# A change to a kernel

A Trainium2 kernel in Tile for eight cores. Each change is traced through the code before it is run; then its result is given, and at the end why.

## The inputs

From the reference program:

~~~python
kernel_name = 'mk_adaln_d1_jaxref_r8_755656'
~~~

The reference program's inputs, by name, type and shape, before any split over the cores:

~~~text
L0_attn_x: bfloat16 [4, 1024, 128]
L0_attn_gamma1: bfloat16 [128]
L0_attn_beta1: bfloat16 [128]
L0_attn_wq: bfloat16 [128, 16, 8]
L0_attn_wk: bfloat16 [128, 16, 8]
L0_attn_wv: bfloat16 [128, 16, 8]
L0_attn_wo: bfloat16 [16, 8, 128]
L0_attn_w1: bfloat16 [128, 512]
L0_attn_b1: bfloat16 [512]
L0_attn_w2: bfloat16 [512, 128]
L0_attn_b2: bfloat16 [128]
L0_ffn_norm_scale: bfloat16 [128]
L0_ffn_w_router: bfloat16 [8, 128]
L0_ffn_w_up: bfloat16 [8, 704, 128]
L0_ffn_w_down: bfloat16 [8, 128, 352]
L0_c: bfloat16 [4, 128]
L0_wmod: bfloat16 [128, 768]
~~~

## The kernel

This version passes the check below.

~~~python
import concourse.bass as bass
import concourse.tile as tile
from concourse import mybir
from concourse.kernels.custom_comms.operand import get_peer_info
from concourse.libnrt import PhysicalAddress, logical_to_physical_core_id
from concourse.replica_groups import get_hbm_peer
F32 = mybir.dt.float32
I32 = mybir.dt.int32
BF = mybir.dt.bfloat16
ACT = mybir.ActivationFunctionType
ALU = mybir.AluOpType
ET = mybir.EngineType
GROUP = [list(range(8))]
AXY = ("core_a", "core_b", "hbm")
def input_shard_spec():
    return {
        "L0_attn_x": (("core_a", "core_b"), "hbm", None),
        "L0_c": (("core_a", "core_b"), None),
        "L0_ffn_w_up": (AXY, None, None),
        "L0_ffn_w_down": (AXY, None, None),
    }
def kernel(tc, ins, outs):
    nc = tc.nc
    out = outs[0]
    E, H, F, NE = 128, 352, 512, 8
    HM, HT = 256, H - 256
    DN = 5 * E
    WM, WW = DN + 2 * HM, DN + 2 * H
    from contextlib import ExitStack
    with ExitStack() as ctx:
        const = ctx.enter_context(tc.tile_pool(name="const", bufs=1))
        work = ctx.enter_context(tc.tile_pool(name="work", bufs=1))
        rot = ctx.enter_context(tc.tile_pool(name="rot", bufs=4))
        sp = ctx.enter_context(tc.tile_pool(name="sp", bufs=16))
        atp = ctx.enter_context(tc.tile_pool(name="atp", bufs=5))
        pf = ctx.enter_context(tc.tile_pool(name="pf", bufs=2, space=bass.MemoryType.PSUM))
        pg = ctx.enter_context(tc.tile_pool(name="pg", bufs=2, space=bass.MemoryType.PSUM))
        pv = ctx.enter_context(tc.tile_pool(name="pv", bufs=2, space=bass.MemoryType.PSUM))
        py = ctx.enter_context(tc.tile_pool(name="py", bufs=2, space=bass.MemoryType.PSUM))
        kvr = work.tile([128, 144], BF, name="kvr")
        wall = const.tile([128, NE, WM], BF, name="wall")
        wtail = const.tile([128, 2, NE, HT], BF, name="wtail")
        gath = [work.tile([128, 8, 2 * E], BF, name=f"gath{k}") for k in range(2)]
        cc = ctx.enter_context(tc.collective(
            replica_groups=GROUP, shared_outs=[kvr[:], wall[:], wtail[:], gath[0][:], gath[1][:]], sems=4))
        ctx.enter_context(tc.manual_schedule(engines={ET.PE, ET.Activation, ET.DVE, ET.Pool}))
        xt = const.tile([128, 4, E], BF, name="xt")
        nc.sync.dma_start(out=xt[:], in_=ins["L0_attn_x"][0].rearrange("(p j) e -> p j e", p=128))
        ccol = const.tile([128, 1], BF, name="ccol")
        nc.scalar.dma_start(out=ccol[:], in_=ins["L0_c"][:, :].rearrange("o e -> e o"))
        nc.scalar.preload_act_table(ACT.Gelu)
        wmod = const.tile([128, 768], BF, name="wmod")
        nc.sync.dma_start(out=wmod[:], in_=ins["L0_wmod"][:, :])
        vecs = const.tile([128, 7], BF, name="vecs")
        nc.sync.dma_start(out=vecs[:, 0:1], in_=ins["L0_attn_gamma1"][:].unsqueeze(1))
        nc.sync.dma_start(out=vecs[:, 1:2], in_=ins["L0_attn_beta1"][:].unsqueeze(1))
        nc.sync.dma_start(out=vecs[:, 2:3], in_=ins["L0_ffn_norm_scale"][:].unsqueeze(1))
        nu = const.tile([128, 2, 2, 128], BF, name="nu")
        nr = const.tile([96, 2, 128], BF, name="nr")
        upv = ins["L0_ffn_w_up"][0].rearrange("(k h) d -> h k d", k=2)
        nc.sync.dma_start(out=nu[:], in_=upv[0:256].rearrange("(p s) k d -> p k s d", s=2))
        nc.sync.dma_start(out=nr[:], in_=upv[256:352])
        wdn = const.tile([128, H], BF, name="wdn")
        nc.sync.dma_start(out=wdn[:], in_=ins["L0_ffn_w_down"][0])
        wdt = const.tile([128, 4, HT], BF, name="wdt")
        nc.sync.dma_start(out=wdt[:], in_=ins["L0_ffn_w_down"][0][:, HM:H].unsqueeze(1).broadcast_to([128, 4, HT]))
        wqkv = const.tile([128, 3, 128], BF, name="wqkv")
        nc.sync.dma_start(out=wqkv[:, 0, :], in_=ins["L0_attn_wk"][:, :, :].rearrange("e h d -> e (h d)"))
        nc.sync.dma_start(out=wqkv[:, 1, :], in_=ins["L0_attn_wv"][:, :, :].rearrange("e h d -> e (h d)"))
        nc.sync.dma_start(out=wqkv[:, 2, :], in_=ins["L0_attn_wq"][:, :, :].rearrange("e h d -> e (h d)"))
        wo = const.tile([128, E], BF, name="wo")
        nc.sync.dma_start(out=wo[:], in_=ins["L0_attn_wo"][:, :, :].rearrange("h d e -> (h d) e"))
        w1 = const.tile([128, F], BF, name="w1")
        nc.sync.dma_start(out=w1[:], in_=ins["L0_attn_w1"][:, :])
        nc.sync.dma_start(out=vecs[:, 3:7], in_=ins["L0_attn_b1"][:].rearrange("(k p) -> p k", p=128))
        w2 = const.tile([128, 4, E], BF, name="w2")
        nc.sync.dma_start(out=w2[:], in_=ins["L0_attn_w2"][:, :].rearrange("(k p) e -> p k e", p=128))
        b2 = const.tile([1, E], BF, name="b2")
        nc.sync.dma_start(out=b2[:], in_=ins["L0_attn_b2"][:].unsqueeze(0))
        wr = const.tile([8, 128], BF, name="wr")
        nc.sync.dma_start(out=wr[:], in_=ins["L0_ffn_w_router"][:, :])
        V, P, A, T = nc.vector, nc.gpsimd, nc.scalar, nc.tensor
        def identity(t):
            P.memset(t[:], 0.0)
            P.affine_select(out=t[:], in_=t[:], compare_op=ALU.not_equal, fill=1.0, base=0,
                            pattern=[[-1, 128]], channel_multiplier=1)
        def rsqrt(src, eps, n, name, scale=None):
            r = work.tile([128, n], F32, name=name)
            if scale is None:
                P.tensor_scalar(r[:], src, eps, None, ALU.add)
            else:
                P.tensor_scalar(r[:], src, scale, eps, ALU.mult, ALU.add)
            P.tensor_tensor(r[:], r[:], nhalf[:, 0:n], ALU.pow)
            return r
        def bn(src):
            st = rot.tile([128, 6], F32, name="bst")
            V.bn_stats(st[:], src)
            return st
        def tiles(g2):
            return (2 * g2, 2 * g2 + 1)
        def sl(g2):
            return slice(2 * g2, 2 * g2 + 2)
        def stats2(src, mv, g2):
            sts = [bn(src[:, j, :]) for j in tiles(g2)]
            for st, j in zip(sts, tiles(g2)):
                V.bn_aggr(mv[:, j, :], st[:])
        nhalf = const.tile([128, 4], F32, name="nhalf")
        P.memset(nhalf[:], -0.5)
        idb = const.tile([128, 128], BF, name="idb")
        identity(idb)
        vx = work.tile([128, 4, 129], BF, name="vx")
        P.memset(vx[:, :, 128:129], 1.0)
        ones = const.tile([1, 128], BF, name="ones")
        P.memset(ones[:], 1.0)
        two = const.tile([1, 128], BF, name="two")
        P.memset(two[:], 2.0)
        wown = const.tile([128, WW], BF, name="wown")
        bmask = const.tile([128, 128], F32, name="bmask")
        bm3 = bmask[:].rearrange("p (h d) -> p h d", d=8)
        sil = const.tile([128, 1], F32, name="sil")
        A.activation(sil[:], ccol[:], ACT.Tanh, scale=0.5)
        u = const.tile([128, 1], F32, name="u")
        uh = const.tile([128, 1], BF, name="uh")
        ul = const.tile([128, 1], BF, name="ul")
        mva = work.tile([128, 4, 2], F32, name="mva")
        mvb = work.tile([128, 4, 2], F32, name="mvb")
        st0, st1 = bn(xt[:, 0, :]), bn(xt[:, 1, :])
        V.bn_aggr(mva[:, 0, :], st0[:])
        V.scalar_tensor_tensor(u[:], sil[:], 1.0, ccol[:], ALU.add, ALU.mult)
        V.bn_aggr(mva[:, 1, :], st1[:])
        V.tensor_copy(uh[:], u[:])
        st2 = bn(xt[:, 2, :])
        V.tensor_tensor(ul[:], u[:], uh[:], ALU.subtract)
        st3 = bn(xt[:, 3, :])
        V.bn_aggr(mva[:, 2, :], st2[:])
        V.bn_aggr(mva[:, 3, :], st3[:])
        ras = [rsqrt(mva[:, sl(g2), 1], 4e-5, 2, f"ra{g2}", scale=4.0) for g2 in range(2)]
        P.memset(bmask[:], 1.0)
        P.affine_select(out=bm3, in_=bm3, compare_op=ALU.is_ge, fill=0.0, base=0,
                        pattern=[[-8, 16], [0, 8]], channel_multiplier=1)
        P.affine_select(out=bm3, in_=bm3, compare_op=ALU.is_ge, fill=0.0, base=7,
                        pattern=[[8, 16], [0, 8]], channel_multiplier=-1)
        uhb, ulb = uh[:].broadcast_to([128, 128]), ul[:].broadcast_to([128, 128])
        mod = const.tile([128, 6, 128], F32, name="mod")
        amul = const.tile([128, 2, 128], F32, name="amul")
        pm0 = pf.tile([128, 2, 128], F32, tag="f", name="pm0")
        pm0a = pv.tile([128, 128], F32, tag="m", name="pm0a")
        T.matmul(pm0a[:], ones[:], two[:], start=True, stop=False)
        T.matmul(pm0a[:], uhb, wmod[:, 128:256], start=False, stop=False)
        T.matmul(pm0a[:], ulb, wmod[:, 128:256], start=False, stop=True)
        T.matmul(pm0[:, 0, :], uhb, wmod[:, 0:128], start=True, stop=False)
        T.matmul(pm0[:, 0, :], ulb, wmod[:, 0:128], start=False, stop=True)
        A.activation(mod[:, 0, :], pm0[:, 0, :], ACT.Copy, scale=0.5)
        pm1 = pf.tile([128, 4, 128], F32, tag="f", name="pm1")
        T.matmul(pm1[:], uhb, wmod[:, 256:768], start=True, stop=False)
        T.matmul(pm1[:], ulb, wmod[:, 256:768], start=False, stop=True)
        A.activation(mod[:, 2:6, :], pm1[:], ACT.Copy, scale=0.5)
        sa, sb = mod[:, 0, :], mod[:, 3, :]
        vecf = const.tile([128, 7], F32, name="vecf")
        V.tensor_copy(vecf[:, 0:3], vecs[:, 0:3])
        gam, bet, nsc = vecf[:, 0:1], vecf[:, 1:2], vecf[:, 2:3]
        nsE = const.tile([128, 1], F32, name="nsE")
        V.tensor_scalar(nsE[:], nsc, E ** 0.5, None, ALU.mult)
        pw = pg.tile([128, 2 * H], BF, tag="m", name="pw")
        for k in range(2):
            for s in range(2):
                T.transpose(pw[:, (1 - k) * HM + 128 * s:(1 - k) * HM + 128 * s + 128], nu[:, k, s, :], idb[:])
            T.transpose(pw[:, 2 * HM + (1 - k) * HT:2 * HM + (2 - k) * HT], nr[:, k, :], idb[0:96, 0:96])
        A.activation(wown[:, DN:WW], pw[:], ACT.Copy, scale=nsE[:])
        pw2 = pv.tile([128, 5, 128], BF, tag="m", name="pw2")
        wdtf = wdt[:].rearrange("p a b -> p (a b)")
        for s in range(2):
            T.transpose(pw2[:, s, :], wdn[:, s:256:2], idb[:])
        for r in range(3):
            T.transpose(pw2[:, 2 + r, :], wdtf[:, 128 * r:128 * r + 128], idb[:])
        A.activation(wown[:, 0:DN], pw2[:].rearrange("p a b -> p (a b)"), ACT.Copy)
        h = work.tile([128, 4, E], F32, name="h")
        hn = work.tile([128, 4, E], BF, name="hn")
        l1T = work.tile([128, 4, 128], BF, name="l1T")
        kp = work.tile([128, 4, 128], BF, name="kp")
        def center(g2):
            ts = []
            for j in tiles(g2):
                t = rot.tile([128, E], F32, name="t1")
                V.scalar_tensor_tensor(t[:], xt[:, j, :], mva[:, j, 0:1], pm0a[:], ALU.subtract, ALU.mult)
                ts.append(t)
            return ts
        def make_h(g2, ts):
            for i, j in enumerate(tiles(g2)):
                V.scalar_tensor_tensor(h[:, j, :], ts[i][:], ras[g2][:, i:i + 1], sa, ALU.mult, ALU.add)
        t0 = center(0)
        make_h(0, t0)
        t1 = center(1)
        stats2(h, mvb, 0)
        make_h(1, t1)
        stats2(h, mvb, 1)
        rbs = [rsqrt(mvb[:, sl(g2), 1], 1e-6, 2, f"rb{g2}") for g2 in range(2)]
        pkvs = py.tile([128, 129], F32, tag="y", name="pkvs")
        def norm(dst, src, mv, r, g2):
            for i, j in enumerate(tiles(g2)):
                V.tensor_scalar(dst[:, j, :], src[:, j, :], mv[:, j, 0:1], r[:, i:i + 1], ALU.subtract, ALU.mult)
        def flip(dst, src, g2):
            pt = pf.tile([128, 2, 128], BF, tag="f", name="pt")
            for i, j in enumerate(tiles(g2)):
                T.transpose(pt[:, i, :], src[:, j, :], idb[:])
            V.tensor_scalar(dst[:, sl(g2), :], pt[:], gam, bet, ALU.mult, ALU.add)
        def kv(g2):
            pk = pv.tile([128, 2, 128], F32, tag="m", name="pk")
            pvv = pg.tile([128, 2, 128], F32, tag="m", name="pvv")
            for i, j in enumerate(tiles(g2)):
                T.matmul(pk[:, i, :], l1T[:, j, :], wqkv[:, 0, :], start=True, stop=True)
                T.matmul(pvv[:, i, :], l1T[:, j, :], wqkv[:, 1, :], start=True, stop=True)
            return pk, pvv
        def kv_out(g2, pkv):
            V.tensor_scalar(kp[:, sl(g2), :], pkv[0][:], 0.0, 0.001, ALU.max, ALU.add)
            A.activation(vx[:, sl(g2), 0:128], pkv[1][:], ACT.Copy)
        norm(hn, h, mvb, rbs[0], 0)
        flip(l1T, hn, 0)
        norm(hn, h, mvb, rbs[1], 1)
        pk0 = kv(0)
        kv_out(0, pk0)
        flip(l1T, hn, 1)
        pk1 = kv(1)
        for j in range(2):
            T.matmul(pkvs[:], kp[:, j, :], vx[:, j, :], start=(j == 0), stop=False)
        kv_out(1, pk1)
        for j in range(2, 4):
            T.matmul(pkvs[:], kp[:, j, :], vx[:, j, :], start=False, stop=(j == 3))
        kvm = work.tile([128, 144], BF, name="kvm")
        V.tensor_scalar(kvm[:, 128:144], bmask[:, 0:128:8], pkvs[:, 128:129], None, ALU.mult)
        V.tensor_tensor(kvm[:, 0:128], pkvs[:, 0:128], bmask[:], ALU.mult)
        for arm in tc.SwitchCoreId([ET.Pool], n=128):
            peer = get_hbm_peer(arm.pa)
            cc.remote_dma(kvr[:], kvm[:], remote_sem=cc.sems[0], pid=peer.peer_pid,
                          routing_id=peer.peer_routing_id, dma_engine_mask=peer.peer_dma_mask)
        cc.wait_inc(cc.sems[0], 16, acquire=[kvr[:]])
        winc = cc.remote_dma_broadcast_einops(wall[:], wown[:, 0:WM], remote_sem=cc.sems[1], repeat="R p f -> S p R f")
        winc += cc.remote_dma_broadcast_einops(wtail[:], wown[:, WM:WW].rearrange("p (k f) -> p k f", k=2),
                                               remote_sem=cc.sems[1], repeat="R p k f -> S p k R f")
        cc.wait_inc(cc.sems[1], winc, acquire=[wall[:], wtail[:]])
        P.memset(wall[0:32, 3:8:4, 4 * E:5 * E], 0.0)
        idf = const.tile([128, 128], F32, name="idf")
        identity(idf)
        qp = work.tile([128, 512], BF, name="qp")
        pns = [pf.tile([128, 2, 144], F32, tag="f", name="pn") for _ in range(2)]
        for g2 in range(2):
            pq = pg.tile([128, 256], F32, tag="m", name="pq")
            T.matmul(pq[:], wqkv[:, 2, :], l1T[:, sl(g2), :], start=True, stop=True)
            V.tensor_scalar(qp[:, 256 * g2:256 * g2 + 256], pq[:], 0.0, 0.001, ALU.max, ALU.add)
        for g2 in range(2):
            for k, w in enumerate((kvm, kvr)):
                for i, j in enumerate(tiles(g2)):
                    T.matmul(pns[g2][:, i, :], qp[:, 128 * j:128 * j + 128], w[:], start=(k == 0 and i == 0), stop=(k == 1),
                             skip_group_check=True)
        gmul = const.tile([128, 2, 128], F32, name="gmul")
        sgn = const.tile([128, 2, 128], F32, name="sgn")
        gv = mod[:, 2:6:3, :]
        V.tensor_scalar(sgn[:], gv, 0.0, 2.0, ALU.is_ge, ALU.mult)
        V.tensor_copy(vecf[:, 3:7], vecs[:, 3:7])
        V.tensor_scalar(sgn[:], sgn[:], -1.0, None, ALU.add)
        add1 = work.tile([128, 4, E], F32, name="add1")
        xa = work.tile([128, 4, E], F32, name="xa")
        mvc = work.tile([128, 4, 2], F32, name="mvc")
        mvd = work.tile([128, 4, 2], F32, name="mvd")
        att = work.tile([128, 4, 128], BF, name="att")
        attT = work.tile([128, 4, 128], BF, name="attT")
        an = work.tile([128, 4, E], BF, name="an")
        l2T = work.tile([128, 4, 128], BF, name="l2T")
        gT = work.tile([128, 4, 512], BF, name="gT")
        x2 = work.tile([128, 4, E], F32, name="x2")
        h2x = work.tile([128, 4, E + 2], F32, name="h2x")
        h2 = h2x[:, :, 0:E]
        P.memset(h2x[:, :, E:E + 1], (1e-6 * E) ** 0.5)
        xnT = work.tile([128, 512], BF, name="xnT")
        base = work.tile([128, 4, E], F32, name="base")
        HV = (0, 1)
        for g2 in HV:
            rden = rot.tile([128, 2, 16], F32, name="rden")
            V.reciprocal(rden[:], pns[g2][:, :, 128:144])
            V.tensor_tensor(
                att[:, sl(g2), :].rearrange("p a (h d) -> p a h d", d=8),
                pns[g2][:, :, 0:128].rearrange("p a (h d) -> p a h d", d=8),
                rden[:].unsqueeze(3).broadcast_to([128, 2, 16, 8]), ALU.mult)
        V.tensor_tensor(gmul[:], gv, sgn[:], ALU.mult)
        V.tensor_scalar(amul[:, 1, :], mod[:, 4, :], 1.0, None, ALU.add)
        gab, gbb = gmul[:, 0:1, :], gmul[:, 1:2, :]
        def keep_warm(n):
            dum = py.tile([128, 512], F32, tag="y", name="dum")
            for _ in range(n):
                T.matmul(dum[:], idb[:], w1[:], start=True, stop=True)
        def att_flip(g2):
            pat = pg.tile([128, 2, 128], BF, tag="m", name="pat")
            for i, j in enumerate(tiles(g2)):
                T.transpose(pat[:, i, :], att[:, j, :], idb[:])
            A.activation(attT[:, sl(g2), :], pat[:], ACT.Copy)
        def proj(g2):
            pa = pv.tile([128, 2, E], F32, tag="m", name="pa")
            for i, j in enumerate(tiles(g2)):
                T.matmul(pa[:, i, :], attT[:, j, :], wo[:], start=True, stop=True)
            return pa
        def add_on(g2, pa):
            V.tensor_tensor(add1[:, sl(g2), :], pa[:], h[:, sl(g2), :], ALU.add)
            stats2(add1, mvc, g2)
            return rsqrt(mvc[:, sl(g2), 1], 1e-6, 2, f"rc{g2}")
        att_flip(0)
        pa0 = proj(0)
        att_flip(1)
        pa1 = proj(1)
        rcs = [add_on(0, pa0)]
        V.scalar_tensor_tensor(gmul[:], gmul[:], 0.25, sgn[:], ALU.max, ALU.mult)
        rcs.append(add_on(1, pa1))
        keep_warm(4)
        for g2 in HV:
            P.tensor_tensor(xa[:, sl(g2), :], add1[:, sl(g2), :], gab.broadcast_to([128, 2, 128]), ALU.mult)
            P.tensor_tensor(xa[:, sl(g2), :], xa[:, sl(g2), :], xt[:, sl(g2), :], ALU.add)
        def up(g2, k):
            ph = (pg if k % 2 else pv).tile([128, 256], F32, tag="m", name="ph")
            T.matmul(ph[:], w1[:, 128 * k:128 * k + 128], l2T[:, sl(g2), :], start=True, stop=True)
            A.activation(gT[:, k, 256 * g2:256 * g2 + 256], ph[:], ACT.Gelu, bias=vecf[:, 3 + k:4 + k])
        def dn_bias():
            po = pf.tile([128, 2, E], F32, tag="f", name="po")
            for i in range(2):
                T.matmul(po[:, i, :], ones[:], b2[:], start=(i == 0), stop=False, skip_group_check=True)
            return po
        def dn(g2, k, po):
            for i, j in enumerate(tiles(g2)):
                T.matmul(po[:, i, :], gT[:, k, 128 * j:128 * j + 128], w2[:, k, :], start=False, stop=(k == 3),
                         skip_group_check=True)
        o2s = [work.tile([128, 2, E], F32, name=f"o2{g2}") for g2 in HV]
        norm(an, add1, mvc, rcs[0], 0)
        flip(l2T, an, 0)
        norm(an, add1, mvc, rcs[1], 1)
        for k in range(4):
            up(0, k)
        flip(l2T, an, 1)
        pwr = py.tile([128, 8], BF, tag="y", name="pwr")
        T.transpose(pwr[:], wr[:], idb[0:8, 0:8])
        wrT = const.tile([128, 8], F32, name="wrT")
        V.tensor_scalar(wrT[:], pwr[:], nsc, None, ALU.mult)
        po0 = dn_bias()
        for k in range(4):
            dn(0, k, po0)
            if k == 2:
                up(1, 0)
        A.activation(o2s[0][:], po0[:], ACT.Gelu)
        for k in range(1, 4):
            up(1, k)
        po1 = dn_bias()
        for k in range(4):
            dn(1, k, po1)
        keep_warm(6)
        A.activation(o2s[1][:], po1[:], ACT.Gelu)
        warm = const.tile([1, 1], F32, name="warm")
        A.activation(warm[:], o2s[1][0:1, 0, 0:1], ACT.Silu)
        def make_x2(g2):
            o2 = o2s[g2]
            V.tensor_tensor(o2[:], o2[:], gab.broadcast_to([128, 2, 128]), ALU.mult)
            V.tensor_tensor(x2[:, sl(g2), :], o2[:], xa[:, sl(g2), :], ALU.add)
            stats2(x2, mvd, g2)
        def center2(g2):
            ts = []
            for j in tiles(g2):
                t = rot.tile([128, E], F32, name="t2")
                V.scalar_tensor_tensor(t[:], x2[:, j, :], mvd[:, j, 0:1], amul[:, 1, :], ALU.subtract, ALU.mult)
                ts.append(t)
            return ts
        def make_h2(g2, rd, ts):
            for i, j in enumerate(tiles(g2)):
                V.scalar_tensor_tensor(h2[:, j, :], ts[i][:], rd[:, i:i + 1], sb, ALU.mult, ALU.add)
        def square(g2):
            ms = work.tile([128, 2], F32, name=f"ms{g2}")
            for i, j in enumerate(tiles(g2)):
                junk = rot.tile([128, E + 1], F32, name="junk")
                if i:
                    V.scalar_tensor_tensor(junk[:], h2x[:, j, 0:E + 1], 1.0, h2x[:, j, 0:E + 1], ALU.mult, ALU.mult,
                                           accum_out=ms[:, i:i + 1])
                else:
                    A.activation(junk[:], h2x[:, j, 0:E + 1], ACT.Square, accum_out=ms[:, i:i + 1])
            return ms
        def flip_h2(g2):
            pt3 = pf.tile([128, 256], F32, tag="f", name="pt3")
            for i, j in enumerate(tiles(g2)):
                T.transpose(pt3[:, 128 * i:128 * i + 128], h2[:, j, :], idf[:])
            return pt3
        r2all = work.tile([128, 4], F32, name="r2all")
        def rms_inv(ms, name):
            r = r2all[:, sl(name)]
            P.tensor_tensor(r, ms[:], nhalf[:, 0:2], ALU.pow)
            return r
        def copy_h2T(g2, pt3):
            h2T = work.tile([128, 256], F32, name=f"h2T{g2}")
            A.activation(h2T[:], pt3[:], ACT.Copy)
            return h2T
        psc = py.tile([128, 4, 8], F32, tag="y", name="psc")
        def raw_scores(g2, h2T):
            for i in range(2):
                T.matmul(psc[:, 2 * g2 + i, :], h2T[:, 128 * i:128 * i + 128], wrT[:], start=True, stop=True)
        def make_xn(g2, r2):
            xn = rot.tile([128, 2, E], BF, name="xn")
            V.tensor_tensor(xn[:], h2[:, sl(g2), :], r2.unsqueeze(2).broadcast_to([128, 2, E]), ALU.mult)
            return xn
        def make_xnT(g2, xn):
            px = pf.tile([128, 256], BF, tag="f", name="px")
            for i in range(2):
                T.transpose(px[:, 128 * i:128 * i + 128], xn[:, i, :], idb[:])
            A.activation(xnT[:, 256 * g2:256 * g2 + 256], px[:], ACT.Copy)
        cw = work.tile([128, 4, 8], F32, name="cw")
        def router():
            mx = work.tile([128, 4, 8], F32, name="mx")
            for i in range(4):
                V.max(mx[:, i, :], psc[:, i, :])
            ex = work.tile([128, 4, 8], F32, name="ex")
            V.tensor_tensor(ex[:], psc[:], mx[:, :, 0:1].broadcast_to([128, 4, 8]), ALU.subtract)
            mk = work.tile([128, 4, 8], F32, name="mk")
            V.tensor_tensor(mk[:], psc[:], mx[:, :, 1:2].broadcast_to([128, 4, 8]), ALU.is_ge)
            yield
            V.tensor_tensor(ex[:], ex[:], r2all[:].unsqueeze(2).broadcast_to([128, 4, 8]), ALU.mult)
            th = work.tile([128, 4, 8], F32, name="th")
            A.activation(th[:], ex[:], ACT.Tanh, scale=-0.5 * E ** 0.5)
            yield
            V.tensor_scalar(ex[:], th[:], 1.0, None, ALU.add)
            yield
            V.reciprocal(ex[:], ex[:])
            yield
            sm = work.tile([128, 4], F32, name="sm")
            V.reduce_sum(sm[:], ex[:], axis=mybir.AxisListType.X)
            V.scalar_tensor_tensor(ex[:], ex[:], -0.5, mk[:], ALU.add, ALU.mult)
            yield
            V.tensor_scalar(sm[:], sm[:], -4.0, None, ALU.add)
            yield
            V.reciprocal(sm[:], sm[:])
            yield
            V.tensor_tensor(cw[:], ex[:], sm[:].unsqueeze(2).broadcast_to([128, 4, 8]), ALU.mult)
        chunks = []
        for e in (0, 4):
            for d in range(2):
                chunks += [(e + d, 0), (e + d, 1)]
            chunks += [(None, 3 * e // 4), (None, 3 * e // 4 + 1)]
            for d in range(2, 4):
                chunks += [(e + d, 0), (e + d, 1)]
            chunks.append((None, 3 * e // 4 + 2))
        units = [chunks[i:i + 2] for i in range(0, 22, 2)]
        NU = len(units)
        def pieces(ch):
            e, s = ch
            if e is not None:
                return [(e, 0, 128, s)]
            e, r = 4 * (s // 3), s % 3
            return [[(e, 0, 96, 2), (e + 1, 96, 128, 2)], [(e + 1, 0, 64, 3), (e + 2, 64, 128, 3)],
                    [(e + 2, 0, 32, 4), (e + 3, 0, 128, 4)]][r]
        def weights(k, ch):
            e, s = ch
            if e is not None:
                return wall[:, e, DN + k * HM + 128 * s:DN + k * HM + 128 * s + 128]
            return wtail[:, k].rearrange("p r f -> p (r f)")[:, 128 * s:128 * s + 128]
        last = {}
        for u in range(NU):
            for i, ch in enumerate(units[u]):
                for q, pc in enumerate(pieces(ch)):
                    last[pc[0]] = last[pc[0] // 2 + 100] = (u, i, q)
        sils = {}
        def gate(hf, u):
            g = pg.tile([128, 2, 256], F32, tag="m", name="g")
            for i, ch in enumerate(units[u]):
                T.matmul(g[:, i, :], weights(0, ch), xnT[:, 256 * hf:256 * hf + 256], start=True, stop=True)
            sils[hf, u] = sp.tile([128, 2, 256], BF, name="s")
            A.activation(sils[hf, u][:], g[:], ACT.Silu)
        by_act = {(0, 5), (0, 8), (1, 0), (1, 3), (1, 6)}
        drain_act = {(0, 1), (0, 3), (1, 1), (1, 2)}
        dng = const.tile([128, 4, DN], BF, name="dng")
        def scale_down(e):
            P.tensor_tensor(dng[:, e - 4, :].rearrange("p (s d) -> p s d", d=128),
                            wall[:, e, 0:DN].rearrange("p (s d) -> p s d", d=128),
                            gbb.broadcast_to([128, 5, 128]), ALU.mult)
        class Half:
            def __init__(self, hf):
                self.hf = hf
                self.at = {}
                self.y = {}
                self.acc = work.tile([128, 2, E], F32, name=f"acc{hf}")
            def val(self, u):
                pool, tag = (pf, "f") if (self.hf or u >= 5) and u % 2 else (pv, "m")
                v = pool.tile([128, 2, 256], F32, tag=tag, name="v")
                for i, ch in enumerate(units[u]):
                    T.matmul(v[:, i, :], weights(1, ch), xnT[:, 256 * self.hf:256 * self.hf + 256],
                             start=True, stop=True)
                at = atp.tile([128, 2, 256], BF, name="at")
                src = v
                if (self.hf, u) in by_act:
                    src = atp.tile([128, 2, 256], BF, name="vb")
                    A.activation(src[:], v[:], ACT.Copy)
                V.tensor_tensor(at[:], src[:], sils[self.hf, u][:], ALU.mult)
                self.at[u] = at
            def down(self, u):
                done = []
                for i, ch in enumerate(units[u]):
                    for q, (e, p0, p1, blk) in enumerate(pieces(ch)):
                        b = e // 2
                        new = b not in self.y
                        if new:
                            self.y[b] = py.tile([128, 2, 2, E], F32, tag="y", name="y")
                        w = dng[p0:p1, e - 4, 128 * blk:128 * blk + 128] if self.hf and e >= 4 else \
                            wall[p0:p1, e, 128 * blk:128 * blk + 128]
                        for t in range(2):
                            T.matmul(self.y[b][:, e % 2, t, :], self.at[u][p0:p1, i, 128 * t:128 * t + 128], w,
                                     start=(new and t == 0), stop=(last[e] == (u, i, q)), skip_group_check=True)
                        if last[b + 100] == (u, i, q):
                            done.append(b)
                return done
            def drain(self, b):
                hf, y, acc = self.hf, self.y[b], self.acc
                cws = cw[:, sl(hf), :]
                if b < 3 or not hf:
                    pr = rot.tile([128, 2, 2, E], F32, name="pr")
                    if (hf, b) in drain_act:
                        for i in range(2):
                            for t in range(2):
                                A.activation(pr[:, i, t, :], y[:, i, t, :], ACT.Copy,
                                             scale=cws[:, t, 2 * b + i:2 * b + i + 1])
                    else:
                        cwv = cws[:, :, 2 * b:2 * b + 2].rearrange("p t e -> p e t")
                        V.tensor_tensor(pr[:], y[:], cwv.unsqueeze(3).broadcast_to([128, 2, 2, E]), ALU.mult)
                    if b == 0:
                        P.tensor_tensor(acc[:], pr[:, 0], pr[:, 1], ALU.add)
                    else:
                        for i in range(2):
                            P.tensor_tensor(acc[:], acc[:], pr[:, i], ALU.add)
                if hf and b == 1:
                    P.tensor_tensor(acc[:], acc[:], gbb.broadcast_to([128, 2, 128]), ALU.mult)
                    P.tensor_tensor(acc[:], acc[:], base[:, sl(hf), :], ALU.add)
                if b == 3:
                    ob = work.tile([128, 2, E], BF, name=f"ob{hf}")
                    if hf:
                        t3 = rot.tile([128, 2, E], F32, name="t3")
                        for t in range(2):
                            V.scalar_tensor_tensor(t3[:, t, :], y[:, 0, t, :], cws[:, t, 6:7], acc[:, t, :],
                                                   ALU.mult, ALU.add)
                        for t in range(2):
                            V.scalar_tensor_tensor(ob[:, t, :], y[:, 1, t, :], cws[:, t, 7:8], t3[:, t, :],
                                                   ALU.mult, ALU.add)
                    else:
                        P.tensor_tensor(acc[:], acc[:], gbb.broadcast_to([128, 2, 128]), ALU.mult)
                        P.tensor_tensor(ob[:], acc[:], base[:, sl(hf), :], ALU.add)
                    ship(hf, ob)
        def ship(k, ob):
            ov = out[:, :, :].rearrange("b (s p j) e -> p (b s) j e", s=2, j=4)[:, :, 2 * k:2 * k + 2, :]
            gk = gath[k][:].rearrange("p r (j e) -> p r j e", j=2)
            for arm in tc.SwitchCoreId([ET.Pool, ET.SP], n=128):
                me = arm.logical % 8
                first = arm.logical - me
                def phys(r):
                    return PhysicalAddress.from_phys(logical_to_physical_core_id(first + r, 0))
                if me:
                    peer = get_peer_info(arm.pa, phys(0))
                    cc.remote_dma(gath[k][:, me, :], ob[:].rearrange("p j e -> p (j e)"), remote_sem=cc.sems[2 + k],
                                  pid=peer.peer_pid, routing_id=peer.peer_routing_id,
                                  dma_engine_mask=peer.peer_dma_mask)
                else:
                    inc = sum(bin(get_peer_info(phys(r), arm.pa).peer_dma_mask).count("1") for r in range(1, 8))
                    nc.sync.dma_start(out=ov[:, 0:1], in_=ob[:].unsqueeze(1))
                    cc.wait_inc(cc.sems[2 + k], inc, acquire=[gath[k][:, 1:8, :]])
                    nc.sync.dma_start(out=ov[:, 1:8], in_=gk[:, 1:8])
        def mk_base(g2):
            P.tensor_tensor(base[:, sl(g2), :], h2[:, sl(g2), :], gbb.broadcast_to([128, 2, 128]), ALU.mult)
            P.tensor_tensor(base[:, sl(g2), :], base[:, sl(g2), :], x2[:, sl(g2), :], ALU.add)
        def x2_a(g2):
            o2 = o2s[g2]
            og = rot.tile([128, 2, E], F32, name="og")
            V.tensor_tensor(og[:], o2[:], gab.broadcast_to([128, 2, 128]), ALU.mult)
            V.tensor_tensor(x2[:, sl(g2), :], og[:], xa[:, sl(g2), :], ALU.add)
        x2_a(0)
        stats2(x2, mvd, 0)
        rd0 = rsqrt(mvd[:, sl(0), 1], 1e-5, 2, "rd0")
        t0 = center2(0)
        x2_a(1)
        make_h2(0, rd0, t0)
        ms0 = square(0)
        p30 = flip_h2(0)
        stats2(x2, mvd, 1)
        r20 = rms_inv(ms0, 0)
        rd1 = rsqrt(mvd[:, sl(1), 1], 1e-5, 2, "rd1")
        h2T0 = copy_h2T(0, p30)
        keep_warm(2)
        raw_scores(0, h2T0)
        keep_warm(1)
        t1 = center2(1)
        xn0 = make_xn(0, r20)
        make_xnT(0, xn0)
        keep_warm(2)
        halves = [Half(0), Half(1)]
        gate(0, 0)
        gate(0, 1)
        make_h2(1, rd1, t1)
        halves[0].val(0)
        ms1 = square(1)
        p31 = flip_h2(1)
        gate(0, 2)
        halves[0].val(1)
        r21 = rms_inv(ms1, 1)
        h2T1 = copy_h2T(1, p31)
        xn1 = make_xn(1, r21)
        gate(0, 3)
        halves[0].val(2)
        raw_scores(1, h2T1)
        make_xnT(1, xn1)
        mk_base(0)
        mk_base(1)
        for e in range(4, 8):
            scale_down(e)
        rt = router()
        ng = 4
        downs, drains = [0, 1, 2], []
        for n in range(3, 2 * NU):
            while ng < min(2 * NU, n + 3):
                gate(ng // NU, ng % NU)
                ng += 1
            next(rt, 0)
            next(rt, 0)
            halves[n // NU].val(n % NU)
            downs.append(n)
            while drains:
                u, b = drains.pop(0)
                halves[u].drain(b)
            while len(downs) > 3:
                m = downs.pop(0)
                drains += [(m // NU, b) for b in halves[m // NU].down(m % NU)]
        while downs:
            for u, b in drains:
                halves[u].drain(b)
            m = downs.pop(0)
            drains = [(m // NU, b) for b in halves[m // NU].down(m % NU)]
        halves[1].drain(3)
~~~

## The check

Each version is built for the chip and then run in the instruction-level simulator with its race detector on. The run must end, and the outputs must be finite and agree with the reference within bounds. A version can fail by a data race, a semaphore race, a deadlock, NaN or inf, wrong values, a read of memory that it has not written, or a refusal by the build. The simulator fills memory that was never written with NaN and refuses most reads of bytes that still belong to an earlier tile. Tile gives a tile its slot at its first write; tiles of one tag take their slots in the order in which the code first writes them, while other ready work may be reordered; a deadlock over slots is found when the kernel is built.

## Change 1, to the kernel above

~~~diff
--- before.py
+++ after.py
@@ -238,7 +238,6 @@
         winc += cc.remote_dma_broadcast_einops(wtail[:], wown[:, WM:WW].rearrange("p (k f) -> p k f", k=2),
                                                remote_sem=cc.sems[1], repeat="R p k f -> S p k R f")
         cc.wait_inc(cc.sems[1], winc, acquire=[wall[:], wtail[:]])
-        P.memset(wall[0:32, 3:8:4, 4 * E:5 * E], 0.0)
         idf = const.tile([128, 128], F32, name="idf")
         identity(idf)
         qp = work.tile([128, 512], BF, name="qp")
@@ -313,6 +312,9 @@
         for g2 in HV:
             P.tensor_tensor(xa[:, sl(g2), :], add1[:, sl(g2), :], gab.broadcast_to([128, 2, 128]), ALU.mult)
             P.tensor_tensor(xa[:, sl(g2), :], xa[:, sl(g2), :], xt[:, sl(g2), :], ALU.add)
+        for e, r, p0, p1 in ((0, 0, 96, 128), (1, 0, 0, 96), (1, 1, 64, 128), (2, 1, 0, 64), (2, 2, 32, 64),
+                             (2, 2, 64, 128), (3, 2, 0, 32)):
+            P.memset(wall[p0:p1, e:8:4, (2 + r) * E:(3 + r) * E], 0.0)
         def up(g2, k):
             ph = (pg if k % 2 else pv).tile([128, 256], F32, tag="m", name="ph")
             T.matmul(ph[:], w1[:, 128 * k:128 * k + 128], l2T[:, sl(g2), :], start=True, stop=True)
@@ -444,10 +446,9 @@
         def pieces(ch):
             e, s = ch
             if e is not None:
-                return [(e, 0, 128, s)]
+                return [(e, s)]
             e, r = 4 * (s // 3), s % 3
-            return [[(e, 0, 96, 2), (e + 1, 96, 128, 2)], [(e + 1, 0, 64, 3), (e + 2, 64, 128, 3)],
-                    [(e + 2, 0, 32, 4), (e + 3, 0, 128, 4)]][r]
+            return [(e + r, 2 + r), (e + r + 1, 2 + r)]
         def weights(k, ch):
             e, s = ch
             if e is not None:
@@ -465,13 +466,18 @@
                 T.matmul(g[:, i, :], weights(0, ch), xnT[:, 256 * hf:256 * hf + 256], start=True, stop=True)
             sils[hf, u] = sp.tile([128, 2, 256], BF, name="s")
             A.activation(sils[hf, u][:], g[:], ACT.Silu)
-        by_act = {(0, 5), (0, 8), (1, 0), (1, 3), (1, 6)}
-        drain_act = {(0, 1), (0, 3), (1, 1), (1, 2)}
-        dng = const.tile([128, 4, DN], BF, name="dng")
-        def scale_down(e):
-            P.tensor_tensor(dng[:, e - 4, :].rearrange("p (s d) -> p s d", d=128),
-                            wall[:, e, 0:DN].rearrange("p (s d) -> p s d", d=128),
-                            gbb.broadcast_to([128, 5, 128]), ALU.mult)
+        by_act = {(0, 5), (0, 8), (1, 3), (1, 6)}
+        drain_act = {(0, 0), (0, 1), (0, 3), (1, 1)}
+        dng = const.tile([128, 6, DN], BF, name="dng")
+        def scale_down(eng, e, g):
+            lo, n, step = [(0, 3, 0), (0, 4, 0), (0, 2, 3), (0, 2, 3)][e % 4]
+            def view(t):
+                v = t.rearrange("p (s d) -> p s d", d=128)
+                if step:
+                    return bass.AP(v.tensor, v.offset, [v.ap[0], [step * 128, 2], [128, 2], [1, 128]])
+                return v[:, 0:n, :]
+            bc = g.unsqueeze(1).broadcast_to([128, 2, 2, 128]) if step else g.broadcast_to([128, n, 128])
+            eng.tensor_tensor(view(dng[:, e - 2, :]), view(wall[:, e, 0:DN]), bc, ALU.mult)
         class Half:
             def __init__(self, hf):
                 self.hf = hf
@@ -479,7 +485,7 @@
                 self.y = {}
                 self.acc = work.tile([128, 2, E], F32, name=f"acc{hf}")
             def val(self, u):
-                pool, tag = (pf, "f") if (self.hf or u >= 5) and u % 2 else (pv, "m")
+                pool, tag = (pf, "f") if not self.hf and u == 2 or (self.hf or u >= 6) and u % 2 else (pv, "m")
                 v = pool.tile([128, 2, 256], F32, tag=tag, name="v")
                 for i, ch in enumerate(units[u]):
                     T.matmul(v[:, i, :], weights(1, ch), xnT[:, 256 * self.hf:256 * self.hf + 256],
@@ -494,15 +500,15 @@
             def down(self, u):
                 done = []
                 for i, ch in enumerate(units[u]):
-                    for q, (e, p0, p1, blk) in enumerate(pieces(ch)):
+                    for q, (e, blk) in enumerate(pieces(ch)):
                         b = e // 2
                         new = b not in self.y
                         if new:
                             self.y[b] = py.tile([128, 2, 2, E], F32, tag="y", name="y")
-                        w = dng[p0:p1, e - 4, 128 * blk:128 * blk + 128] if self.hf and e >= 4 else \
-                            wall[p0:p1, e, 128 * blk:128 * blk + 128]
+                        src = dng[:, e - 2] if self.hf and e >= 2 else wall[:, e]
+                        w = src[:, 128 * blk:128 * blk + 128]
                         for t in range(2):
-                            T.matmul(self.y[b][:, e % 2, t, :], self.at[u][p0:p1, i, 128 * t:128 * t + 128], w,
+                            T.matmul(self.y[b][:, e % 2, t, :], self.at[u][:, i, 128 * t:128 * t + 128], w,
                                      start=(new and t == 0), stop=(last[e] == (u, i, q)), skip_group_check=True)
                         if last[b + 100] == (u, i, q):
                             done.append(b)
@@ -510,7 +516,7 @@
             def drain(self, b):
                 hf, y, acc = self.hf, self.y[b], self.acc
                 cws = cw[:, sl(hf), :]
-                if b < 3 or not hf:
+                if b < 2 or not hf:
                     pr = rot.tile([128, 2, 2, E], F32, name="pr")
                     if (hf, b) in drain_act:
                         for i in range(2):
@@ -522,26 +528,26 @@
                         V.tensor_tensor(pr[:], y[:], cwv.unsqueeze(3).broadcast_to([128, 2, 2, E]), ALU.mult)
                     if b == 0:
                         P.tensor_tensor(acc[:], pr[:, 0], pr[:, 1], ALU.add)
+                        if hf:
+                            P.tensor_tensor(acc[:], acc[:], gbb.broadcast_to([128, 2, 128]), ALU.mult)
+                            P.tensor_tensor(acc[:], acc[:], base[:, sl(hf), :], ALU.add)
                     else:
                         for i in range(2):
                             P.tensor_tensor(acc[:], acc[:], pr[:, i], ALU.add)
-                if hf and b == 1:
-                    P.tensor_tensor(acc[:], acc[:], gbb.broadcast_to([128, 2, 128]), ALU.mult)
-                    P.tensor_tensor(acc[:], acc[:], base[:, sl(hf), :], ALU.add)
+                dst = acc
                 if b == 3:
-                    ob = work.tile([128, 2, E], BF, name=f"ob{hf}")
-                    if hf:
-                        t3 = rot.tile([128, 2, E], F32, name="t3")
+                    dst = work.tile([128, 2, E], BF, name=f"ob{hf}")
+                if hf and b > 1:
+                    t3 = rot.tile([128, 2, E], F32, name="t3")
+                    for src, to, i in ((acc, t3, 0), (t3, dst, 1)):
                         for t in range(2):
-                            V.scalar_tensor_tensor(t3[:, t, :], y[:, 0, t, :], cws[:, t, 6:7], acc[:, t, :],
-                                                   ALU.mult, ALU.add)
-                        for t in range(2):
-                            V.scalar_tensor_tensor(ob[:, t, :], y[:, 1, t, :], cws[:, t, 7:8], t3[:, t, :],
-                                                   ALU.mult, ALU.add)
-                    else:
+                            V.scalar_tensor_tensor(to[:, t, :], y[:, i, t, :], cws[:, t, 2 * b + i:2 * b + i + 1],
+                                                   src[:, t, :], ALU.mult, ALU.add)
+                if b == 3:
+                    if not hf:
                         P.tensor_tensor(acc[:], acc[:], gbb.broadcast_to([128, 2, 128]), ALU.mult)
-                        P.tensor_tensor(ob[:], acc[:], base[:, sl(hf), :], ALU.add)
-                    ship(hf, ob)
+                        P.tensor_tensor(dst[:], acc[:], base[:, sl(hf), :], ALU.add)
+                    ship(hf, dst)
         def ship(k, ob):
             ov = out[:, :, :].rearrange("b (s p j) e -> p (b s) j e", s=2, j=4)[:, :, 2 * k:2 * k + 2, :]
             gk = gath[k][:].rearrange("p r (j e) -> p r j e", j=2)
@@ -588,25 +594,24 @@
         make_xnT(0, xn0)
         keep_warm(2)
         halves = [Half(0), Half(1)]
+        gmb = const.tile([128, 1, 128], BF, name="gmb")
         gate(0, 0)
         gate(0, 1)
         make_h2(1, rd1, t1)
         halves[0].val(0)
+        V.tensor_copy(gmb[:], gbb)
+        scale_down(P, 5, gbb)
+        scale_down(V, 2, gmb[:])
         ms1 = square(1)
+        halves[0].val(1)
         p31 = flip_h2(1)
         gate(0, 2)
-        halves[0].val(1)
+        halves[0].val(2)
         r21 = rms_inv(ms1, 1)
         h2T1 = copy_h2T(1, p31)
-        xn1 = make_xn(1, r21)
         gate(0, 3)
-        halves[0].val(2)
-        raw_scores(1, h2T1)
-        make_xnT(1, xn1)
+        scale_down(P, 6, gbb)
         mk_base(0)
-        mk_base(1)
-        for e in range(4, 8):
-            scale_down(e)
         rt = router()
         ng = 4
         downs, drains = [0, 1, 2], []
@@ -614,8 +619,18 @@
             while ng < min(2 * NU, n + 3):
                 gate(ng // NU, ng % NU)
                 ng += 1
-            next(rt, 0)
-            next(rt, 0)
+            if n == 3:
+                raw_scores(1, h2T1)
+                xn1 = make_xn(1, r21)
+                mk_base(1)
+                scale_down(P, 7, gbb)
+            if n == 5:
+                make_xnT(1, xn1)
+            if n in (8, 9):
+                scale_down(V, n - 5, gmb[:])
+            if n > 3:
+                next(rt, 0)
+                next(rt, 0)
             halves[n // NU].val(n % NU)
             downs.append(n)
             while drains:
~~~

### Trace

1. The hunks, in order.
 - The memset of `wall[0:32, 3:8:4, 4 * E:5 * E]` goes.
 - Seven Pool memsets on partition ranges of `wall` blocks 2 to 4 come in after the `xa` loop.
 - `pieces` returns pairs (expert, block) without partition ranges.
 - `by_act` and `drain_act` change. `dng` grows to 6 experts, and `scale_down` takes an engine and a gate and builds an AP by hand.
 - `val` picks tag "f" for half 0 unit 2, and for odd units of half 0 from 6 instead of 5.
 - `down` reads all 128 partitions, from `dng` for experts 2 and up in half 1.
 - `drain` folds gate and base in after b = 0 in half 1, and uses V for b = 2 and 3.
 - The preamble gains `gmb`, and scale calls move. `raw_scores(1)`, `make_xn(1)`, `mk_base(1)` and `make_xnT(1)` move into the loop at n = 3 and 5, and the router steps run under `if n > 3`.

2. Do the memsets leave exactly the needed rows? Each expert has 96 tail rows, so four experts fill chunks r = 0, 1, 2. Chunk 0 holds e on 0..96 and e+1 on 96..128. Chunk 1 holds e+1 on 0..64 and e+2 on 64..128. Chunk 2 holds e+2 on 0..32 and e+3 on 32..128. The zeroed ranges are: e block 2, 96..128; e+1 block 2, 0..96; e+1 block 3, 64..128; e+2 block 3, 0..64; e+2 block 4, 32..64 and 64..128; e+3 block 4, 0..32. These are exact complements. `e:8:4` covers e and e+4. The new `pieces` gives (0,2),(1,2); (1,3),(2,3); (2,4),(3,4), so the sums match the old partial contractions.

3. Are the memsets ordered? They are Pool writes after `cc.wait_inc(cc.sems[1], winc, acquire=[wall[:], wtail[:]])` and before every `scale_down` and `down` in the text. Start partitions are 0, 32, 64 and 96. The tracked dependencies cover the readers on PE and DVE.

4. Does `scale_down` cover what half 1 reads? Experts 2..7 are scaled by calls (P,5), (V,2), (P,6), (P,7), then `n in (8, 9)` gives (V,3) and (V,4). For e%4 = 0 it writes blocks 0..2, for 1 blocks 0..3. For 2 and 3 the AP has outer step 384, count 2, and inner step 128, count 2: blocks 0, 1, 3, 4. Expert 3 or 7 needs 0, 1, 4. Every block read is written. The gate view becomes [128,1,1,128] broadcast to [128,2,2,128]: three free dims. `gmb` is written by `V.tensor_copy(gmb[:], gbb)` first. Half 1's first down is m = 11, issued at n = 14, later than n = 9. Bytes: `dng` adds 2560 and `gmb` 256 per partition, small growth.

5. Half 1 arithmetic: after b = 0, acc is multiplied by the gate and base is added; b = 1 adds `pr` from pre-scaled weights; b = 2 goes acc to t3 to acc; b = 3 goes to `ob1`. Each term gets the gate once. `mk_base(1)` at n = 3 precedes it. Half 0 keeps unscaled `wall` and the gate at b = 3. Consistent.

6. Can PSUM slots of tag "y" cycle? `psc` holds one of two. `y[0]` of half 0 is first written by down(0) at n = 3 and takes the other. `y[1]` starts in down(2) at n = 5 and needs the slot of `psc`. The readers of `psc` are all before the router's first yield, issued at n = 4. No cycle there. Tag "f": p31 and v of unit 2 use two slots, and the copy that frees p31 waits only on its transposes. Closed.

7. Is `xnT` half 1 written before use? `make_xnT(1)` runs at n = 5; gate number 11 is issued when n + 3 > 11, at n = 9. Closed.

8. Is `cw` written before `drain` reads it? `cw[:]` is written only by the router's last segment. The yields are after: `mk`; `th`; `V.tensor_scalar(ex[:], th[:], 1.0, ...)`; `V.reciprocal(ex[:], ex[:])`; the `sm` sum with the `ex` product; the -4.0 add; `V.reciprocal(sm[:], sm[:])`. Seven yields make eight segments, so eight `next` calls are needed.
 Before the change, calls ran twice per trip at n = 3, 4, 5, 6: eight by the middle of n = 6. Now `if n > 3` starts them at n = 4: segments 1, 2 at n = 4; 3, 4 at n = 5; 5, 6 at n = 6; 7, 8 at n = 7. `cw` is written at n = 7.

9. When does the first drain come? The unchanged lines start `downs` at [0, 1, 2]. n = 3 appends 3 and pops 0; n = 4 pops 1; n = 5 pops 2. Unit 2 is chunks (None,0) and (None,1). Their pieces are (0,2),(1,2) and (1,3),(2,3), so expert 1 occurs last at (2, 1, 0), and `last[100]` is that. down(2) therefore returns [0], and `drains` becomes [(0, 0)]. At n = 6 the order is: two `next` calls (segments 5, 6), `val(6)`, then `halves[0].drain(0)`.
 (0, 0) is now in `drain_act`, so it issues `A.activation(pr[:, i, t, :], y[:, i, t, :], ACT.Copy, scale=cws[:, t, ...])` with `cws = cw[:, sl(0), :]`.

10. Could another write fill `cw` first? The name appears in its tile() call, in the router's final line and in `drain`. No memset touches it. The engines follow program order under `manual_schedule`, and a dependency tracker can only pair this read with earlier writes, of which there are none. The write at n = 7 would even be held behind the read. With a slot given at the first write, the tile has no written bytes at this read.

11. Does a later drain matter? Drain(0,1) follows down(5) at n = 8, so it comes after the write. Only the drain at n = 6 is early, but all four of its activations take the unwritten scale.

12. Weighing: layout, scaling and slots close. The router starts one trip late while the first drain keeps its trip, so the read of `cw` precedes its only write on every schedule. The forecast is a read of never-written memory, whether met at the build or in the simulator; NaN in the output would be the secondary form.

Verdict before the run: it reads memory that it has not written, or goes out of bounds (chance of passing: 4 in 100).

### Result

The version read memory that it had not written, or went out of bounds.

~~~text
concourse.bass_interp.WorkerFailure: Worker process crashed during simulation: 1 (exit code 1), 2 (exit code 1), 3 (exit code 1), 4 (exit code 1), 5 (exit code 1), 6 (exit code 1), 7 (exit code 1)
Worker 1 raised RuntimeError: Attempt to read data for sbuf tensor cw_624 (id: 93) accessed memory that's uninitialized
(The other workers' errors are in this exception's `raised`, and on stderr.)
~~~

## Trying a fix

Steps 8 to 10 already found this: the SBUF tensor `cw_624` (id 93) that worker 1 reports is `cw`, whose only write is segment 8 of the router at n = 7, while `halves[0].drain(0)` reads it as scale at n = 6. A repair must finish eight segments by n = 6; a third `next` per trip does, keeping the later start.

~~~diff
--- before.py
+++ after.py
@@ -632,4 +632,5 @@
                 next(rt, 0)
                 next(rt, 0)
+                next(rt, 0)
             halves[n // NU].val(n % NU)
             downs.append(n)
~~~

Segments 1 to 3 now come at n = 4, 4 to 6 at n = 5, and 7 and 8 at n = 6, before `val(6)` and the first drain; the ninth call returns its default. The readers of `psc` stay at n = 4, ahead of the `y[1]` that takes its slot at n = 5, and no tile is added. What remains is a fault in the later drains or in the scaled weights of half 1, which the early stop hid; their coverage and slots recount cleanly. Chance of passing: 88 in 100.

The patched version passed the check.

The run confirms that eight segments finished ahead of the first drain are enough, and the parts of the change that stayed passed with it; the patched version was not run on a chip. The patch cures the fault and gives up only part of the delay: the router starts at n = 4 but ends at n = 6 instead of 7. "A repair must finish eight segments by n = 6" is too strong, since a later first drain would also do.

## Why change 1 failed

The deciding rule is the code's own order together with the check's stated ban on unwritten reads: a dependency can pair a read only with an earlier write. In the kernel before the change the calls began at n = 3, which alone put the eighth ahead of the first drain.

On a chip (not run) the drain would scale expert outputs 0 and 1 of half 0 by leftover SBUF bytes, and that sum goes into `out`, so harm follows from the code.

The trace in hindsight. The forecast was right and so was the cause. Steps 8 and 9 decided it, and recounted, both hold; step 10 rightly finds no other writer.

One false step. Step 6 says the copy that frees p31 "waits only on its transposes". The Activation queue is strict FIFO, so that copy also stands behind the `Silu` of `gate(0, 2)`, issued just before it; neither waits for `val(2)`, so the conclusion stands.

The patched version keeps the memsets, `dng` views, gate folding and tags, so its pass settles the doubts of steps 2 to 7 for the simulator.

To carry over. When a change delays the start of a generator that is advanced a fixed number of times per trip, count its yields to the trip of its last write, and compare that with the trip in which the software pipeline first reads the result; where the two fall in one trip, the order of the lines within it decides.
